# A change to a kernel

A Trainium2 kernel in Tile for eight cores. Each change is traced through the code before it is run; then its result is given, and at the end why.

## The inputs

From the reference program:

~~~python
kernel_name = 'mk_adaln_ffn_d1_seqx_r2_6159af'
~~~

The reference program's inputs, by name, type and shape, before any split over the cores:

~~~text
x: bfloat16 [4, 1024, 1024]
fside_BxSxS_0: bfloat16 [4, 1024, 1024]
cond_512: bfloat16 [4, 256]
L0_cond_w: bfloat16 [1024]
L0_cond_u: bfloat16 [1024]
L0_ffn_workspace: bfloat16 [16, 1024]
L0_ffn_compete_w: bfloat16 [16, 1024]
L0_ffn_compete_b: bfloat16 [16]
L0_ffn_write_w: bfloat16 [1024, 1024]
L0_ffn_write_b: bfloat16 [1024]
L0_ffn_in_proj_w: bfloat16 [3072, 1024]
L0_ffn_in_proj_b: bfloat16 [3072]
L0_ffn_out_proj_w: bfloat16 [1024, 1024]
L0_ffn_out_proj_b: bfloat16 [1024]
L0_ffn_ig_w: bfloat16 [1, 1024]
L0_ffn_ig_b: bfloat16 [1]
L0_ffn_norm_pre_w: bfloat16 [1024]
L0_ffn_norm_post_w: bfloat16 [1024]
~~~

## The kernel

This version passes the check below. Lines that stand in the diff are not repeated here, as marked.

~~~python
import numpy as np
from concourse import bass, mybir
from concourse.libnrt import (
    PhysicalAddress,
    get_dma_mask_from_physical,
    logical_to_physical_core_id,
)
BF = mybir.dt.bfloat16
F32 = mybir.dt.float32
A = mybir.AluOpType
AF = mybir.ActivationFunctionType
AX = mybir.AxisListType
ENG = mybir.EngineType
G = 2
NB = G // 2
TL = 1024 // G
NT = TL // 128
# ... lines 18 to 23 stand in the diff
        "x": (bax, None, None),
        "fside_BxSxS_0": (bax, None, None),
        "cond_512": (bax, None),
        "L0_ffn_write_w": (("core_a", "core_b", "hbm"), None),
        "L0_ffn_out_proj_w": (None, ("core_a", "core_b", "hbm")),
    }
def _phys(arm, r):
    lg0 = arm.logical - arm.logical % 8
    return logical_to_physical_core_id(lg0 + r, arm.node_id_4 & 1, trn_type="TRN2")
def group_send(tc, cc, sem, moves):
    for arm in tc.SwitchCoreId([ENG.Pool], n=256):
        r = arm.logical % 8
        g0 = r - r % G
        per = 16 // G
        taken = 0
        ts = []
        for m in range(G):
            pd = _phys(arm, g0 + m)
            pa = PhysicalAddress.from_phys(pd)
            free = get_dma_mask_from_physical(arm.pa.phys, pd) & ~taken
            es = [e for e in range(16) if free >> e & 1][:per]
            assert len(es) == per
            mask = sum(1 << e for e in es)
            taken |= mask
            pieces = [
                ([bass.Src(s)], [bass.Dst(d, rid=pa.rid, pnc=pa.pnc, write_sem=sem.sem)])
                for s, d in moves(r, m)
            ]
            ts.append(bass.RemoteDMATransfer(dma_engine_mask=mask, pieces=pieces))
        cc.remote_dma_fused(ts)
def kernel(tc, ins, outs):
    nc = tc.nc
    out = outs[0]
    x, ks = ins["x"], ins["fside_BxSxS_0"]
    V, S, P, T, Y = nc.vector, nc.scalar, nc.gpsimd, nc.tensor, nc.sync
    pid = Y.partition_id()
    h = pid % G
    eye = nc.inline_tensor(np.eye(128, dtype=np.float32), name="c_eye")
    p = np.arange(128)
    sel8 = np.zeros((128, 8), np.float32); sel8[p, (p // 16) % 4] = 1.0
    smask = np.zeros((128, 16), np.float32); smask[p, p % 16] = 1.0
    jcol = ((p // 16) % 4 + 1).astype(np.float32)[:, None]
    consts = nc.inline_tensor(np.concatenate([sel8, smask, jcol], 1), name="c_misc")
    from contextlib import ExitStack
    es = ExitStack()
    with es:
        es.enter_context(nc.allow_low_precision(reason="bf16 operands, fp32 accumulation"))
        pp = es.enter_context(tc.sbuf_pool(name="pp", bufs=1))
        ps = es.enter_context(tc.psum_pool(name="ps", bufs=2))
        eyef = pp.tile([128, 128], F32, name="eyef")
        cst = pp.tile([128, 25], F32, name="cst")
        P.dma_start(out=eyef[:], in_=eye[:, :])
        P.dma_start(out=cst[:], in_=consts[:, :])
        idb = pp.tile([128, 128], BF, name="idb")
        V.tensor_copy(idb[:], eyef[:])
        NV = 2 * CL + 48
        vrow = pp.tile([64, 128], BF, name="vrow")
        cview = lambda a: a.rearrange("(c p) -> c p", p=128)
        Y.dma_start(out=vrow[0:CL, :], in_=cview(ins["L0_cond_w"][bass.ds(h * (CL * 128), CL * 128)]))
        Y.dma_start(out=vrow[CL:2 * CL, :], in_=cview(ins["L0_cond_u"][bass.ds(h * (CL * 128), CL * 128)]))
        condb = pp.tile([128, NB, 256], BF, name="condb")
        for lb in range(NB):
            Y.dma_start(out=condb[:, lb, :], in_=ins["cond_512"][lb:lb + 1, :].partition_broadcast(128) if False else ins["cond_512"][lb:lb + 1, :].broadcast_to([128, 256]))
        es1 = es.enter_context(ExitStack())
        s1 = es1.enter_context(tc.sbuf_pool(name="s1", bufs=2))
        wsh = s1.tile([128, 4, D], BF, name="wsh", bufs=1)
        Y.dma_start(out=wsh[:, 0, :], in_=ins["L0_ffn_write_w"][:, :])
        Y.dma_start(out=wsh[:, 1, :], in_=ins["L0_ffn_in_proj_w"][bass.ds(pid * 128 + D, 128), :])
        Y.dma_start(out=wsh[:, 2, :], in_=ins["L0_ffn_in_proj_w"][bass.ds(pid * 128 + 2 * D, 128), :])
        Y.dma_start(out=wsh[:, 3, :].rearrange("p (t j) -> p t j", t=8),
                    in_=ins["L0_ffn_out_proj_w"].rearrange("(t p) j -> p t j", p=128))
        kn, xn = [], []
        HC = max(CL // 2, 1)
        for lb in range(NB):
            kt = s1.tile([128, 8, CL * 128], BF, name=f"kn{lb}", bufs=1)
            xt = s1.tile([128, 8, CL * 128], BF, name=f"xn{lb}", bufs=1)
            for c0 in range(0, CL, HC):
                w_ = HC * 128
                for t_, src in ((kt, ks), (xt, x)):
                    Y.dma_start(out=t_[:, :, c0 * 128:c0 * 128 + w_],
                                in_=src[lb].rearrange("(t p) c -> p t c", p=128)[:, :, bass.ds(h * (CL * 128) + c0 * 128, w_)])
            kn.append(kt); xn.append(xt)
# ... lines 106 to 120 stand in the diff
        epsb = pp.tile([128, 4], F32, name="epsb")
        for i, val in enumerate((1e-6, 1e-8, -1e-8, 0.0)):
            V.memset(epsb[:, i:i + 1], val)
        EPS6, E8, NE8 = epsb[:, 0:1], epsb[:, 1:2], epsb[:, 2:3]
        tsum = pp.tile([128, NB], F32, name="tsum")
        V.reduce_sum(tsum[:], condb[:], axis=AX.X)
        S.activation(tsum[:], tsum[:], AF.Tanh, scale=0.5)
        tf = pp.tile([128, NB], F32, name="tf")
        V.tensor_scalar(tf[:], tsum[:], 0.5, 0.5, A.mult, A.add)
        hfac = pp.tile([128, NB], F32, name="hfac")
        V.tensor_scalar(hfac[:], tf[:], 0.5, 0.5, A.mult, A.add)
        gfac = pp.tile([128, NB], F32, name="gfac")
        V.tensor_scalar(gfac[:], tf[:], 0.1, 0.4, A.mult, A.add)
        ew = pp.tile([128, CL], F32, name="ew")
        S.activation(ew[:], vc1[:, 0:CL], AF.Exp)
        S.activation(ew[:], ew[:], AF.Exp, scale=-1.0)
        dec = pp.tile([128, NB, CL], F32, name="dec")
        for lb in range(NB):
            V.tensor_scalar(dec[:, lb, :], ew[:], hfac[:, lb:lb + 1], None, A.mult)
        dec2 = pp.tile([128, NB, CL], F32, name="dec2")
        V.tensor_tensor(dec2[:], dec[:], dec[:], A.mult)
        um = pp.tile([128, CL], F32, name="um")
        V.tensor_scalar(um[:], vc1[:, CL:2 * CL], -1.0, 30.0, A.mult, A.add)
        dg = pp.tile([128, NB, CL, 128], BF, name="dg")
        for lb in range(NB):
            for c in range(CL):
                V.tensor_scalar(dg[:, lb, c, :], eyef[:], dec[:, lb, c:c + 1], None, A.mult)
        wts = wsh
        wta = [pp.tile([128, 8, D], BF, name=f"wta{i}") for i in range(4)]
        xT0 = [pp.tile([128, 8, TL], BF, name=f"xT0_{lb}") for lb in range(NB)]
        pall = [[pp.tile([128, KC, D], BF, name=f"pall{ly}_{lb}") for lb in range(NB)] for ly in range(2)]
        vall = [[pp.tile([128, G, 8], F32, name=f"vall{ly}_{lb}") for lb in range(NB)] for ly in range(2)]
        gat = [[nc.dram_tensor(f"gat{lb}_{t}", [7, 128, D], BF) for t in range(NT)] for lb in range(NB)]
        vown = [[pp.tile([128, KC, 8], F32, name=f"vown{ly}_{lb}") for lb in range(NB)] for ly in range(2)]
        so = [g[:, :, :] for l in gat for g in l] + [t[:] for t in wta] + [t[:] for t in xT0] + [t[:] for l in pall + vall + vown for t in l]
        nsem = 4 + NB * CL + 2 * NB + NB * NT
        cc = es.enter_context(tc.collective(replica_groups=[list(range(8))], shared_outs=so, sems=nsem))
        sems = list(cc.sems)
        wsem = sems[0:4]
        xsem = sems[4:4 + NB * CL]
# ... lines 161 to 167 stand in the diff
            inc = cc.remote_dma_broadcast_einops(wta[i][:], wts[:, i, :], remote_sem=wsem[i], repeat="R p f -> S p R f")
            cc.wait_inc(wsem[i], inc, acquire=[wta[i][:]])
        def parity(ap):
            return ap.rearrange("p (t two) -> p two t", two=2)
        st = {}
# ... lines 173 to 179 stand in the diff
            S.copy(kv[:], parity(tp[:]))
            ek = s1.tile([128, 2, 512], BF, name="ek")
            V.tensor_scalar(ek[:], kv[:], 30.0, None, A.min)
            act0.append(S.activation(ek[:], ek[:], AF.Exp))
            ekv = s1.tile([128, 2, 512], BF, name="ekv")
            V.tensor_tensor(ekv[:], ek[:], kv[:], A.mult)
            eu = s1.tile([128, 2, 512], BF, name="eu", bufs=NA)
            V.tensor_scalar(eu[:], kv[:], um[:, c:c + 1], None, A.min)
# ... lines 188 to 197 stand in the diff
            st[lb, c] = [ek, ekv, eu, euv, th]
        def wkv_scan(lb, c):
            ek, ekv = st[lb, c][:2]
            d2 = dec2[:, lb, c:c + 1].to_broadcast([128, 512])
# ... lines 202 to 214 stand in the diff
                V.memset(bw[:, 512:513], 0.0)
                V.tensor_tensor_scan(bw[:, 0:512][:, ::-1], d2, zb[:, ::-1], 0.0, A.mult, A.add)
                res.append((fw, bw))
            st[lb, c].append(res)
# ... lines 219 to 225 stand in the diff
            T.matmul(nd[:, 1, :], dgc, bw[:, 1:513], start=True, stop=False)
            T.matmul(nd[:, 1, :], idb[:], fw[:, 1:513], start=False, stop=False)
            T.matmul(nd[:, 1, :], idb[:], eloc[:, 1, :], start=False, stop=True)
            return nd
        def wkv_out(lb, c):
            _, _, eu, euv, th, _ = st[lb, c]
            den = wkv_sum(lb, c, 0, eu)
            num = wkv_sum(lb, c, 1, euv)
            dn = s1.tile([128, 2, 512], F32, name="dn", bufs=1)
            S.activation(dn[:], den[:], AF.Relu, bias=NE8)
            S.activation(dn[:], dn[:], AF.Ln, bias=E8)
            rd = s1.tile([128, 2, 512], BF, name="rd")
            S.activation(rd[:], dn[:], AF.Exp, scale=-1.0)
            wt = s1.tile([128, 2, 512], BF, name="wt")
# ... lines 240 to 265 stand in the diff
        npre, npost, wb, bq, bk, bv = (vc[:, 8 * i:8 * i + 8] for i in range(6))
        bqb = pp.tile([128, 8], BF, name="bqb")
        V.tensor_copy(bqb[:], bq)
        ones_r = pp.tile([1, 128], BF, name="ones_r")
# ... lines 270 to 279 stand in the diff
        V.tensor_copy(cw8[:], cwT[:].unsqueeze(2).to_broadcast([128, 8, 8, 16]))
        wsb = []
        for lb in range(NB):
            w_ = pp.tile([128, 8, 16], F32, name=f"wsb{lb}")
            V.tensor_tensor(w_[:], tpc[:, 128:256].rearrange("p (c s) -> p c s", c=8), wb.unsqueeze(2).to_broadcast([128, 8, 16]), A.add)
            wsb.append(w_)
        KB = [pp.tile([128, 8, 32], BF, name=f"KB{lb}") for lb in range(NB)]
        VB = [pp.tile([128, 8, 32], BF, name=f"VB{lb}") for lb in range(NB)]
        for t_ in KB + VB:
            V.memset(t_[:], 0.0)
# ... lines 290 to 358 stand in the diff
            V.tensor_scalar(ng[:], g8[:, 0:1], -1.0, None, A.mult)
            z4 = wk_.tile([128, 4], F32, name="z4")
            zs = wk_.tile([128, 1], F32, name="zs")
            S.activation(z4[:], g8[:, 0:4], AF.Exp, bias=ng[:], accum_out=zs[:])
            rz = wk_.tile([128, 1], F32, name="rz")
            V.reciprocal(rz[:], zs[:])
            C = wk_.tile([128, KC, 16], BF, name="C")
            for kc in range(KC):
                vo = vo_[:, kc, :]
                cnt = wk_.tile([128, 1], F32, name="cnt")
                c4 = wk_.tile([128, 4], F32, name="c4")
                V.tensor_scalar(c4[:], vo[:, 0:4], g8[:, 3:4], None, A.is_ge, A.add, accum_out=cnt[:])
                eo = wk_.tile([128, 1], F32, name="eo")
                S.activation(eo[:], vo[:, 0:1], AF.Exp, bias=ng[:])
                sl = wk_.tile([128, 1], F32, name="sl")
# ... lines 374 to 397 stand in the diff
            wsn = wk_.tile([128, 8, 16], F32, name="wsn")
            V.tensor_tensor(wsn[:], yw[:], rw[:].unsqueeze(1).to_broadcast([128, 8, 16]), A.mult)
            wsq = wk_.tile([128, 8, 16], BF, name="wsq")
            V.tensor_tensor(wsq[:], wsn[:], npost.unsqueeze(2).to_broadcast([128, 8, 16]), A.mult)
            if not final:
                V.tensor_tensor(wsn[:], wsn[:], npost.unsqueeze(2).to_broadcast([128, 8, 16]), A.mult)
                V.tensor_tensor(wsb[lb][:], wsn[:], wb.unsqueeze(2).to_broadcast([128, 8, 16]), A.add)
            kk = big(1, wsq)
            for q_ in range(2):
                pr = slice(64 * q_, 64 * q_ + 64)
# ... lines 408 to 484 stand in the diff
                g_ = gat[lb][t]
                sm_ = gsem[lb * NT + t]
                for arm in tc.SwitchCoreId([ENG.Pool], n=256):
                    r = arm.logical % 8
                    p0 = _phys(arm, 0)
                    if r:
                        pa = PhysicalAddress.from_phys(p0)
                        cc.remote_dma(g_[r - 1], fo[lb][t][:], remote_sem=sm_, pid=pa.pnc, routing_id=pa.rid,
                                      dma_engine_mask=get_dma_mask_from_physical(arm.pa.phys, p0))
# ... lines 494 to 502 stand in the diff
~~~

## The check

Each version is built for the chip and then run in the instruction-level simulator with its race detector on. The run must end, and the outputs must be finite and agree with the reference within bounds. A version can fail by a data race, a semaphore race, a deadlock, NaN or inf, wrong values, a read of memory that it has not written, or a refusal by the build. The simulator fills memory that was never written with NaN and refuses most reads of bytes that still belong to an earlier tile. Tile gives a tile its slot at its first write; tiles of one tag take their slots in the order in which the code first writes them, while other ready work may be reordered; a deadlock over slots is found when the kernel is built.

## Change 1, to the kernel above

~~~diff
--- before.py
+++ after.py
@@ -18,6 +18,7 @@
 CL = 8 // G
 KC = G // 2
 D = 1024
+SMB = 1
 def input_shard_spec():
     bax = ("core_a", "core_b") if G == 2 else "core_a"
     return {
@@ -106,15 +107,15 @@
         for i, nm in enumerate(["L0_ffn_norm_pre_w", "L0_ffn_norm_post_w", "L0_ffn_write_b"]):
             Y.dma_start(out=vrow[2 * CL + 8 * i:2 * CL + 8 * i + 8, :], in_=cview(ins[nm]))
         Y.dma_start(out=vrow[2 * CL + 24:2 * CL + 48, :], in_=cview(ins["L0_ffn_in_proj_b"]))
-        cwn = pp.tile([16, D], BF, name="cwn")
-        wsn0 = pp.tile([16, D], BF, name="wsn0")
-        Y.dma_start(out=cwn[:], in_=ins["L0_ffn_compete_w"][:, :])
-        Y.dma_start(out=wsn0[:], in_=ins["L0_ffn_workspace"][:, :])
-        bo = pp.tile([1, D], BF, name="bo")
-        Y.dma_start(out=bo[:], in_=ins["L0_ffn_out_proj_b"].rearrange("(o d) -> o d", o=1))
+        rows = pp.tile([128, D], BF, name="rows")
+        Y.dma_start(out=rows[0:16, :], in_=ins["L0_ffn_compete_w"][:, :])
+        Y.dma_start(out=rows[32:48, :], in_=ins["L0_ffn_workspace"][:, :])
+        Y.dma_start(out=rows[64:65, :], in_=ins["L0_ffn_out_proj_b"].rearrange("(o d) -> o d", o=1))
         npb = pp.tile([128, D], BF, name="npb")
         Y.dma_start(out=npb[:], in_=ins["L0_ffn_norm_post_w"].rearrange("(o d) -> o d", o=1).broadcast_to([128, D]))
-        tpv = ps.tile([128, 1024], BF, name="tp")
+        wq = pp.tile([128, 8, D], BF, name="wq")
+        Y.dma_start(out=wq[:], in_=ins["L0_ffn_in_proj_w"][0:D, :].rearrange("(c p) d -> p c d", p=128))
+        tpv = ps.tile([128, 1024], BF, name="tp", bufs=2)
         T.transpose(tpv[:, 0:2 * CL], vrow[0:2 * CL, :], idb[0:2 * CL, 0:2 * CL])
         vc1 = pp.tile([128, 2 * CL], F32, name="vc1")
         V.tensor_copy(vc1[:], tpv[:, 0:2 * CL])
@@ -161,7 +162,7 @@
         psem = sems[4 + NB * CL:4 + NB * CL + 2 * NB]
         gsem = sems[4 + NB * CL + 2 * NB:]
         def weight_T(i):
-            tp = ps.tile([128, 1024], BF, name="tp")
+            tp = ps.tile([128, 1024], BF, name="tp", bufs=2)
             for c in range(8):
                 T.transpose(tp[:, c * 128:c * 128 + 128], wsh[:, i, c * 128:c * 128 + 128], idb[:])
             (V.tensor_copy if i % 2 else S.copy)(wts[:, i, :], tp[:])
@@ -173,7 +174,7 @@
         act0 = []
         NA = NB * CL
         def wkv_prep(lb, c):
-            tp = ps.tile([128, 1024], BF, name="tp")
+            tp = ps.tile([128, 1024], BF, name="tp", bufs=2)
             for t in range(8):
                 T.transpose(tp[:, t * 128:t * 128 + 128], kn[lb][:, t, c * 128:c * 128 + 128], idb[:])
             kv = s1.tile([128, 2, 512], BF, name="kv")
@@ -188,10 +189,10 @@
             act0.append(S.activation(eu[:], eu[:], AF.Exp, bias=vc1[:, CL + c:CL + c + 1]))
             euv = s1.tile([128, 2, 512], BF, name="euv", bufs=NA)
             P.tensor_tensor(euv[:], eu[:], kv[:], A.mult)
-            tx = ps.tile([128, 1024], BF, name="tp")
+            tx = ps.tile([128, 1024], BF, name="tp", bufs=2)
             for t in range(8):
                 T.transpose(tx[:, t * 128:t * 128 + 128], xn[lb][:, t, c * 128:c * 128 + 128], idb[:])
-            tf_ = s1.tile([128, 2, 512], F32, name="tf_")
+            tf_ = s1.tile([128, 2, 512], F32, name="tf_", bufs=1)
             act0.append(S.activation(tf_[:], parity(tx[:]), AF.Tanh, scale=0.5))
             th = s1.tile([128, 2, 512], BF, name="th", bufs=NA)
             V.tensor_scalar(th[:], tf_[:], 1.0, None, A.add)
@@ -202,13 +203,13 @@
             dgc = dg[:, lb, c, :]
             res = []
             for q_, e in (("k", ek), ("n", ekv)):
-                zf = ps.tile([128, 512], F32, name="sm")
+                zf = ps.tile([128, 512], F32, name="sm", bufs=SMB)
                 T.matmul(zf[:], idb[:], e[:, 1, :], start=True, stop=False)
                 T.matmul(zf[:], dgc, e[:, 0, :], start=False, stop=True)
                 fw = s1.tile([128, 514], BF, name=f"fw{q_}", bufs=2)
                 V.memset(fw[:, 0:1], 0.0)
                 V.tensor_tensor_scan(fw[:, 1:513], d2, zf[:], 0.0, A.mult, A.add)
-                zb = ps.tile([128, 512], F32, name="sm")
+                zb = ps.tile([128, 512], F32, name="sm", bufs=SMB)
                 T.matmul(zb[:], idb[:], e[:, 0, :], start=True, stop=False)
                 T.matmul(zb[:], dgc, e[:, 1, :], start=False, stop=True)
                 bw = s1.tile([128, 514], BF, name=f"bw{q_}", bufs=2)
@@ -219,7 +220,7 @@
         def wkv_sum(lb, c, q_, eloc):
             fw, bw = st[lb, c][5][q_]
             dgc = dg[:, lb, c, :]
-            nd = ps.tile([128, 2, 512], F32, name="acc")
+            nd = ps.tile([128, 2, 512], F32, name="acc", bufs=2)
             T.matmul(nd[:, 0, :], dgc, fw[:, 0:512], start=True, stop=False)
             T.matmul(nd[:, 0, :], idb[:], bw[:, 0:512], start=False, stop=False)
             T.matmul(nd[:, 0, :], idb[:], eloc[:, 0, :], start=False, stop=True)
@@ -240,26 +241,34 @@
             P.tensor_tensor(wt[:], th[:], rd[:], A.mult)
             xc = s1.tile([128, 1024], BF, name="xc", bufs=CL if NB == 1 else 4)
             V.scalar_tensor_tensor(parity(xc[:]), num[:], gfac[:, lb:lb + 1], wt[:], A.mult, A.mult)
+            st[lb, c].append(xc)
+        def x_send(lb, c):
+            xc = st[lb, c][6]
             def moves(r, m):
                 return [(xc[:, m * TL:(m + 1) * TL], xT0[lb][:, (r % G) * CL + c, :])]
             group_send(tc, cc, xsem[lb * CL + c], moves)
-        for i in range(4):
-            weight_T(i)
-        for lb in range(NB):
-            for c in range(CL):
-                wkv_prep(lb, c)
-        nosync = mybir.DependencyInfo(mybir.DependencyClass.NoSync, mybir.DependencyReason.DATA)
-        late = S.preload_act_table_set("natural_log_exp_and_others")
-        for a_ in act0:
-            tc.add_manual_dep(late.ins, a_.ins.name, nosync, reason="one table switch")
-        es.enter_context(tc.issue_after(late.ins))
-        for lb in range(NB):
-            for c in range(CL):
+        with tc.manual_schedule(engines={ENG.Pool}):
+            for i in range(4):
+                weight_T(i)
+            for lb in range(NB):
+                for c in range(CL):
+                    wkv_prep(lb, c)
+            nosync = mybir.DependencyInfo(mybir.DependencyClass.NoSync, mybir.DependencyReason.DATA)
+            late = S.preload_act_table_set("natural_log_exp_and_others")
+            for a_ in act0:
+                tc.add_manual_dep(late.ins, a_.ins.name, nosync, reason="one table switch")
+            es.enter_context(tc.issue_after(late.ins))
+            todo = [(lb, c) for lb in range(NB) for c in range(CL)]
+            for i, (lb, c) in enumerate(todo):
                 wkv_scan(lb, c)
                 wkv_out(lb, c)
+                if i:
+                    x_send(*todo[i - 1])
+            x_send(*todo[-1])
+        for lb in range(NB):
             for c in range(CL):
                 cc.wait_inc(xsem[lb * CL + c], 16, acquire=[xT0[lb][:]])
-        tpv2 = ps.tile([128, 1024], BF, name="tp")
+        tpv2 = ps.tile([128, 1024], BF, name="tp", bufs=2)
         T.transpose(tpv2[:, 0:NV], vrow[0:NV, :], idb[0:NV, 0:NV])
         vc = pp.tile([128, 48], F32, name="vc")
         V.tensor_copy(vc[:], tpv2[:, 2 * CL:NV])
@@ -270,10 +279,10 @@
         V.memset(ones_r[:], 1.0)
         onesm = pp.tile([128, 128], BF, name="onesm")
         V.memset(onesm[:], 1.0)
-        tpc = ps.tile([128, 1024], BF, name="tp")
+        tpc = ps.tile([128, 1024], BF, name="tp", bufs=2)
         for c in range(8):
-            T.transpose(tpc[:, c * 16:c * 16 + 16], cwn[:, c * 128:c * 128 + 128], idb[0:16, 0:16])
-            T.transpose(tpc[:, 128 + c * 16:128 + c * 16 + 16], wsn0[:, c * 128:c * 128 + 128], idb[0:16, 0:16])
+            T.transpose(tpc[:, c * 16:c * 16 + 16], rows[0:16, c * 128:c * 128 + 128], idb[0:16, 0:16])
+            T.transpose(tpc[:, 128 + c * 16:128 + c * 16 + 16], rows[32:48, c * 128:c * 128 + 128], idb[32:48, 32:48])
         cwT = pp.tile([128, 8, 16], F32, name="cwT")
         V.tensor_tensor(cwT[:], tpc[:, 0:128].rearrange("p (c s) -> p c s", c=8), npre.unsqueeze(2).to_broadcast([128, 8, 16]), A.mult)
         cw8 = pp.tile([128, 8, 8, 16], BF, name="cw8")
@@ -290,69 +299,70 @@
         es1.close()
         p2 = es.enter_context(tc.sbuf_pool(name="p2", bufs=1, reuse_waits="tile"))
         wk_ = es.enter_context(tc.sbuf_pool(name="wk", bufs=2, reuse_waits="tile"))
-        wq = p2.tile([128, 8, D], BF, name="wq")
-        Y.dma_start(out=wq[:], in_=ins["L0_ffn_in_proj_w"][0:D, :].rearrange("(c p) d -> p c d", p=128))
-        xnat0 = [p2.tile([128, NT, D], BF, name=f"xnat0_{lb}") for lb in range(NB)]
-        for lb in range(NB):
-            for t in range(NT):
-                tp = ps.tile([128, 1024], BF, name="tp")
-                for c in range(8):
-                    T.transpose(tp[:, c * 128:c * 128 + 128], xT0[lb][:, c, t * 128:t * 128 + 128], idb[:])
-                (V.tensor_copy if t % 2 else S.copy)(xnat0[lb][:, t, :], tp[:])
-        xown = [p2.tile([128, NT, D], BF, name=f"xown{lb}") for lb in range(NB)]
-        for lb in range(NB):
-            Y.dma_start(out=xown[lb][:], in_=x[lb][bass.ds(h * TL, TL), :].rearrange("(t p) d -> p t d", p=128))
+        xnat0 = [p2.tile([128, NT, D], BF, name=f"xnat_{lb}") for lb in range(NB)]
+        xT1 = [p2.tile([128, 8, TL], BF, name=f"xT1_{lb}") for lb in range(NB)]
+        xnat1 = [p2.tile([128, NT, D], BF, name=f"xnat1_{lb}") for lb in range(NB)]
+        fo = [[p2.tile([128, D], BF, name=f"fo{lb}_{t}") for t in range(NT)] for lb in range(NB)]
         def rstd_of(ssum, n, out_name, inv=1.0 / D):
             r_ = wk_.tile([128, n], F32, name=out_name)
             S.activation(r_[:], ssum, AF.Ln, scale=inv, bias=EPS6)
             S.activation(r_[:], r_[:], AF.Exp, scale=-0.5)
             return r_
-        def layer(ly, lb, xT, xnat, final):
-            lg = ps.tile([128, NT, 128], F32, name="sm")
-            for t in range(NT):
-                for c in range(8):
-                    T.matmul(lg[:, t, :], xT[:, c, t * 128:t * 128 + 128], cw8[:, c, :, :].rearrange("p a s -> p (a s)"), start=(c == 0), stop=(c == 7))
-            ss = wk_.tile([128, NT], F32, name="ss")
-            junk = wk_.tile([128, D], BF, name="junk")
-            for t in range(NT):
-                S.activation(junk[:], xnat[:, t, :], AF.Square, accum_out=ss[:, t:t + 1])
+        L = {}
+        def logits(ly, lb, t, xT):
+            if t == 0:
+                L[ly, lb] = ps.tile([128, NT, 128], F32, name="lg", bufs=1)
+            for c in range(8):
+                T.matmul(L[ly, lb][:, t, :], xT[:, c, t * 128:t * 128 + 128], cw8[:, c, :, :].rearrange("p a s -> p (a s)"), start=(c == 0), stop=(c == 7))
+        def route(ly, lb, xnat, ss):
+            lg = L[ly, lb]
             rs = rstd_of(ss[:], NT, "rs")
             lgn = wk_.tile([128, NT, 128], F32, name="lgn")
             V.tensor_tensor(lgn[:], lg[:], rs[:].unsqueeze(2).to_broadcast([128, NT, 128]), A.mult)
-            lt = ps.tile([128, TL], F32, name="sm")
+            lt = ps.tile([128, TL], F32, name="sm", bufs=SMB)
             for t in range(NT):
                 T.transpose(lt[:, t * 128:t * 128 + 128], lgn[:, t, :], eyef[:])
             v8 = wk_.tile([128, 8], F32, name="v8")
             V.max(v8[:], lt[:])
+            nm = wk_.tile([128, 1], F32, name="nm")
+            V.tensor_scalar(nm[:], v8[:, 0:1], -1.0, None, A.mult)
             vj = wk_.tile([128, 1], F32, name="vj")
             j8 = wk_.tile([128, 8], F32, name="j8")
             V.scalar_tensor_tensor(j8[:], v8[:], 1.0, cst[:, 0:8], A.mult, A.mult, accum_out=vj[:])
-            nm = wk_.tile([128, 1], F32, name="nm")
-            V.tensor_scalar(nm[:], v8[:, 0:1], -1.0, None, A.mult)
             e_ = wk_.tile([64, TL], F32, name="e_")
             S.activation(e_[:], lt[0:64, :], AF.Exp, bias=nm[0:64, :])
             W = wk_.tile([64, TL], BF, name="W")
             V.scalar_tensor_tensor(W[:], lt[0:64, :], vj[0:64, :], e_[:], A.is_ge, A.mult)
-            tw = ps.tile([128, 1024], BF, name="tp")
+            tw = ps.tile([128, 1024], BF, name="tp", bufs=2)
             for t in range(NT):
                 T.transpose(tw[:, t * 64:t * 64 + 64], W[:, t * 128:t * 128 + 128], idb[0:64, 0:64])
             WT = wk_.tile([128, NT, 64], BF, name="WT")
             V.tensor_copy(WT[:], tw[:, 0:NT * 64].rearrange("p (t s) -> p t s", t=NT))
-            pm = ps.tile([64, 2, 512], F32, name="acc")
-            for hf in range(2):
-                for t in range(NT):
-                    T.matmul(pm[:, hf, :], WT[:, t, :], xnat[:, t, hf * 512:hf * 512 + 512], start=(t == 0), stop=(t == NT - 1))
-            pb = wk_.tile([64, D], BF, name="pb")
-            V.tensor_copy(pb[:, 0:512], pm[:, 0, :])
-            S.copy(pb[:, 512:1024], pm[:, 1, :])
+            pm = ps.tile([128, 512], F32, name="sm", bufs=SMB)
+            for t in range(NT):
+                for hf in range(2):
+                    T.matmul(pm[hf * 64:hf * 64 + 64, :], WT[:, t, :], xnat[:, t, hf * 512:hf * 512 + 512], start=(t == 0), stop=(t == NT - 1), tile_position=(0, 64 * hf))
+            pb = wk_.tile([128, 512], BF, name="pb")
+            V.tensor_copy(pb[:], pm[:])
             pa_, va_, vo_ = pall[ly][lb], vall[ly][lb], vown[ly][lb]
             def moves(r, m):
                 me = r % G
-                return [(pb[:], pa_[(me % 2) * 64:(me % 2) * 64 + 64, me // 2, :]),
+                rw_ = slice((me % 2) * 64, (me % 2) * 64 + 64)
+                return [(pb[0:64, :], pa_[rw_, me // 2, 0:512]),
+                        (pb[64:128, :], pa_[rw_, me // 2, 512:1024]),
                         (v8[:], va_[:, me, :]),
-                        (v8[0:64, :], vo_[(me % 2) * 64:(me % 2) * 64 + 64, me // 2, :])]
+                        (v8[0:64, :], vo_[rw_, me // 2, :])]
             group_send(tc, cc, psem[ly * NB + lb], moves)
             cc.wait_inc(psem[ly * NB + lb], 16, acquire=[pa_[:], va_[:], vo_[:]])
+        def big(i, rhs):
+            o_ = ps.tile([128, 8, 16], F32, name="sm", bufs=SMB)
+            for j in range(8):
+                for c in range(8):
+                    T.matmul(o_[:, j, :], wta[i][:, j, c * 128:c * 128 + 128], rhs[:, c, :], start=(c == 0), stop=(c == 7))
+            return o_
+        def workspace(ly, lb):
+            final = ly == 1
+            pa_, va_, vo_ = pall[ly][lb], vall[ly][lb], vown[ly][lb]
             g8 = wk_.tile([128, 8], F32, name="g8")
             V.max(g8[:], va_[:].rearrange("p m v -> p (m v)"))
             ng = wk_.tile([128, 1], F32, name="ng")
@@ -374,24 +384,18 @@
                 V.tensor_scalar(sl[:], cnt[:], cst[:, 24:25], rz[:], A.is_equal, A.mult)
                 V.tensor_tensor(sl[:], sl[:], eo[:], A.mult)
                 V.tensor_scalar(C[:, kc, :], cst[:, 8:24], sl[:], None, A.mult)
-            wx = ps.tile([128, 8, 16], F32, name="sm")
+            wx = ps.tile([128, 8, 16], F32, name="sm", bufs=SMB)
             for c in range(8):
                 for kc in range(KC):
                     T.matmul(wx[:, c, :], pa_[:, kc, c * 128:c * 128 + 128], C[:, kc, :], start=(kc == 0), stop=(kc == KC - 1))
             wxb = wk_.tile([128, 8, 16], BF, name="wxb")
             V.tensor_copy(wxb[:], wx[:])
-            def big(i, rhs):
-                o_ = ps.tile([128, 8, 16], F32, name="sm")
-                for j in range(8):
-                    for c in range(8):
-                        T.matmul(o_[:, j, :], wta[i][:, j, c * 128:c * 128 + 128], rhs[:, c, :], start=(c == 0), stop=(c == 7))
-                return o_
             wr = big(0, wxb)
             yw = wk_.tile([128, 8, 16], F32, name="yw")
             V.tensor_tensor(yw[:], wr[:], wsb[lb][:], A.add)
             sqw = wk_.tile([128, 8, 16], BF, name="sqw")
             V.tensor_tensor(sqw[:], yw[:], yw[:], A.mult)
-            sw = ps.tile([128, 16], F32, name="sm")
+            sw = ps.tile([128, 16], F32, name="sm", bufs=SMB)
             for c in range(8):
                 T.matmul(sw[:], onesm[:], sqw[:, c, :], start=(c == 0), stop=(c == 7))
             rw = rstd_of(sw[:], 16, "rw")
@@ -408,77 +412,112 @@
                 V.tensor_tensor(KB[lb][pr, :, 16 * q_:16 * q_ + 16], kk[pr, :, :], bk[pr, :].unsqueeze(2).to_broadcast([64, 8, 16]), A.add)
             Mb = wk_.tile([128, 8, 256], BF, name="Mb")
             for c2 in range(2):
-                mp = ps.tile([128, 4, 256], F32, name="acc")
+                mp = ps.tile([128, 4, 256], F32, name="acc", bufs=2)
                 for c in range(4):
                     for j in range(8):
                         T.matmul(mp[:, c, j * 32:j * 32 + 32], wq[:, j, (c2 * 4 + c) * 128:(c2 * 4 + c) * 128 + 128], KB[lb][:, j, :], start=True, stop=True)
                 (V.tensor_copy if c2 else S.copy)(Mb[:, c2 * 4:c2 * 4 + 4, :], mp[:])
-            sbp = ps.tile([1, 256], F32, name="sm")
+            sbp = ps.tile([1, 256], F32, name="sm", bufs=SMB)
             for j in range(8):
                 T.matmul(sbp[:, j * 32:j * 32 + 32], bqb[:, j:j + 1], KB[lb][:, j, :], start=True, stop=True)
             sbr = wk_.tile([1, 256], BF, name="sbr")
             V.tensor_copy(sbr[:], sbp[:])
+            return wsq, Mb, sbr
+        def values(lb, wsq):
             vv = big(2, wsq)
             for q_ in range(2):
                 pr = slice(64 * q_, 64 * q_ + 64)
                 V.tensor_tensor(VB[lb][pr, :, 16 * q_:16 * q_ + 16], vv[pr, :, :], bv[pr, :].unsqueeze(2).to_broadcast([64, 8, 16]), A.add)
             Nb = wk_.tile([128, 2, D], BF, name="Nb")
             for g2 in range(2):
-                np_ = ps.tile([128, 2, 512], F32, name="acc")
+                np_ = ps.tile([128, 2, 512], F32, name="acc", bufs=2)
                 for hf in range(2):
                     for j4 in range(4):
                         j = g2 * 4 + j4
                         T.matmul(np_[32 * j4:32 * j4 + 32, hf, :], VB[lb][:, j, :], wta[3][:, j, hf * 512:hf * 512 + 512], start=True, stop=True, tile_position=(0, 32 * j4))
                 (V.tensor_copy if g2 else S.copy)(Nb[:, g2, :], np_[:].rearrange("p a f -> p (a f)"))
+            return Nb
+        def scores(t2, xT, Mb, sbr):
+            sc = ps.tile([128, 2, 256], F32, name="sm", bufs=SMB)
+            for i in range(2):
+                t = t2 * 2 + i
+                T.matmul(sc[:, i, :], ones_r[:], sbr[:], start=True, stop=False)
+                for c in range(8):
+                    T.matmul(sc[:, i, :], xT[:, c, t * 128:t * 128 + 128], Mb[:, c, :], start=False, stop=(c == 7))
+            sc3 = sc[:].rearrange("p t (h s) -> p (t h) s", s=16)
+            mx = wk_.tile([128, 32], F32, name="mx")
+            V.reduce_max(mx[:], sc3, axis=AX.X)
+            sh = wk_.tile([128, 32, 16], F32, name="sh")
+            V.tensor_tensor(sh[:], sc3, mx[:].unsqueeze(2).to_broadcast([128, 32, 16]), A.subtract)
+            ex = wk_.tile([128, 32, 16], BF, name="ex")
+            S.activation(ex[:], sh[:], AF.Exp, scale=0.125)
+            zz = wk_.tile([128, 32], F32, name="zz")
+            V.reduce_sum(zz[:], ex[:], axis=AX.X)
+            rzz = wk_.tile([128, 32], F32, name="rzz")
+            V.reciprocal(rzz[:], zz[:])
+            at = wk_.tile([128, 32, 16], BF, name="at")
+            P.tensor_tensor(at[:], ex[:], rzz[:].unsqueeze(2).to_broadcast([128, 32, 16]), A.mult)
+            return at
+        def attend(t, at, xnat, Nb):
+            ta = ps.tile([128, 1024], BF, name="tp", bufs=2)
+            for k2 in range(2):
+                T.transpose(ta[:, k2 * 128:k2 * 128 + 128], at[:].rearrange("p h s -> p (h s)")[:, (t % 2) * 256 + k2 * 128:(t % 2) * 256 + k2 * 128 + 128], idb[:])
+            aT = wk_.tile([128, 2, 128], BF, name="aT")
+            V.tensor_copy(aT[:], ta[:, 0:256].rearrange("p (k t) -> p k t", k=2))
+            ob = ps.tile([128, 2, 512], F32, name="acc", bufs=2)
+            for hf in range(2):
+                fs = slice(hf * 512, hf * 512 + 512)
+                T.matmul(ob[:, hf, :], onesm[64:65, :], rows[64:65, fs], start=True, stop=False)
+                T.matmul(ob[:, hf, :], idb[:], xnat[:, t, fs], start=False, stop=False)
+                for k2 in range(2):
+                    T.matmul(ob[:, hf, :], aT[:, k2, :], Nb[:, k2, fs], start=False, stop=(k2 == 1))
+            so_ = wk_.tile([128, 1], F32, name="so_")
+            jk = wk_.tile([128, D], BF, name="jk")
+            obf = ob[:].rearrange("p a f -> p (a f)")
+            S.activation(jk[:], obf, AF.Square, accum_out=so_[:])
+            ro = rstd_of(so_[:], 1, "ro")
+            return obf, ro
+        def layer(ly, lb, xT, xnat, ss, first, second):
+            route(ly, lb, xnat, ss)
+            wsq, Mb, sbr = workspace(ly, lb)
+            ats = [scores(0, xT, Mb, sbr)]
+            Nb = values(lb, wsq)
+            for t2 in range(1, NT // 2):
+                ats.append(scores(t2, xT, Mb, sbr))
             for t in range(NT):
-                ts_ = slice(t * 128, t * 128 + 128)
-                sc = ps.tile([128, 256], F32, name="sm")
-                T.matmul(sc[:], ones_r[:], sbr[:], start=True, stop=False)
+                first(t, *attend(t, ats[t // 2], xnat, Nb))
+                if t:
+                    second(t - 1)
+            second(NT - 1)
+        ss = [[wk_.tile([128, NT], F32, name=f"ss{ly}_{lb}", bufs=1) for lb in range(NB)] for ly in range(2)]
+        for lb in range(NB):
+            for t in range(NT):
+                tp = ps.tile([128, 1024], BF, name="tp", bufs=2)
                 for c in range(8):
-                    T.matmul(sc[:], xT[:, c, ts_], Mb[:, c, :], start=False, stop=(c == 7))
-                sc3 = sc[:].rearrange("p (h s) -> p h s", s=16)
-                mx = wk_.tile([128, 16], F32, name="mx")
-                V.reduce_max(mx[:], sc3, axis=AX.X)
-                sh = wk_.tile([128, 16, 16], F32, name="sh")
-                V.tensor_tensor(sh[:], sc3, mx[:].unsqueeze(2).to_broadcast([128, 16, 16]), A.subtract)
-                ex = wk_.tile([128, 16, 16], BF, name="ex")
-                S.activation(ex[:], sh[:], AF.Exp, scale=0.125)
-                zz = wk_.tile([128, 16], F32, name="zz")
-                V.reduce_sum(zz[:], ex[:], axis=AX.X)
-                rzz = wk_.tile([128, 16], F32, name="rzz")
-                V.reciprocal(rzz[:], zz[:])
-                at = wk_.tile([128, 16, 16], BF, name="at")
-                P.tensor_tensor(at[:], ex[:], rzz[:].unsqueeze(2).to_broadcast([128, 16, 16]), A.mult)
-                ta = ps.tile([128, 1024], BF, name="tp")
-                for k2 in range(2):
-                    T.transpose(ta[:, k2 * 128:k2 * 128 + 128], at[:].rearrange("p h s -> p (h s)")[:, k2 * 128:k2 * 128 + 128], idb[:])
-                aT = wk_.tile([128, 2, 128], BF, name="aT")
-                V.tensor_copy(aT[:], ta[:, 0:256].rearrange("p (k t) -> p k t", k=2))
-                ob = ps.tile([128, 2, 512], F32, name="acc")
-                for hf in range(2):
-                    fs = slice(hf * 512, hf * 512 + 512)
-                    T.matmul(ob[:, hf, :], ones_r[:], bo[:, fs], start=True, stop=False)
-                    T.matmul(ob[:, hf, :], idb[:], xnat[:, t, fs], start=False, stop=False)
-                    for k2 in range(2):
-                        T.matmul(ob[:, hf, :], aT[:, k2, :], Nb[:, k2, fs], start=False, stop=(k2 == 1))
-                so_ = wk_.tile([128, 1], F32, name="so_")
-                jk = wk_.tile([128, D], BF, name="jk")
-                obf = ob[:].rearrange("p a f -> p (a f)")
-                S.activation(jk[:], obf, AF.Square, accum_out=so_[:])
-                ro = rstd_of(so_[:], 1, "ro")
-                yield t, obf, ro
-        xT1 = [p2.tile([128, 8, TL], BF, name=f"xT1_{lb}") for lb in range(NB)]
-        xnat1 = [p2.tile([128, NT, D], BF, name=f"xnat1_{lb}") for lb in range(NB)]
-        for lb in range(NB):
-            for t, o_, ro in layer(0, lb, xT0[lb], xnat0[lb], False):
+                    T.transpose(tp[:, c * 128:c * 128 + 128], xT0[lb][:, c, t * 128:t * 128 + 128], idb[:])
+                junk = wk_.tile([128, D], BF, name="junk")
+                S.activation(junk[:], tp[:], AF.Square, accum_out=ss[0][lb][:, t:t + 1])
+                V.tensor_copy(xnat0[lb][:, t, :], tp[:])
+                logits(0, lb, t, xT0[lb])
+        def ends1(lb):
+            def first(t, o_, ro):
                 V.scalar_tensor_tensor(xnat1[lb][:, t, :], o_, ro[:], npb[:], A.mult, A.mult)
-                tp = ps.tile([128, 1024], BF, name="tp")
+            def second(t):
+                tp = ps.tile([128, 1024], BF, name="tp", bufs=2)
                 for c in range(8):
                     T.transpose(tp[:, c * 128:c * 128 + 128], xnat1[lb][:, t, c * 128:c * 128 + 128], idb[:])
-                S.copy(xT1[lb][:, :, t * 128:t * 128 + 128], tp[:].rearrange("p (c t) -> p c t", c=8))
-        fo = [[p2.tile([128, D], BF, name=f"fo{lb}_{t}") for t in range(NT)] for lb in range(NB)]
-        for lb in range(NB):
-            for t, o_, ro in layer(1, lb, xT1[lb], xnat1[lb], True):
+                V.tensor_copy(xT1[lb][:, :, t * 128:t * 128 + 128], tp[:].rearrange("p (c t) -> p c t", c=8))
+                junk = wk_.tile([128, D], BF, name="junk")
+                S.activation(junk[:], xnat1[lb][:, t, :], AF.Square, accum_out=ss[1][lb][:, t:t + 1])
+                logits(1, lb, t, xT1[lb])
+            return first, second
+        for lb in range(NB):
+            layer(0, lb, xT0[lb], xnat0[lb], ss[0][lb], *ends1(lb))
+        xown = [p2.tile([128, NT, D], BF, name=f"xnat_{lb}") for lb in range(NB)]
+        for lb in range(NB):
+            Y.dma_start(out=xown[lb][:], in_=x[lb][bass.ds(h * TL, TL), :].rearrange("(t p) d -> p t d", p=128))
+        def ends2(lb):
+            def first(t, o_, ro):
                 y2 = wk_.tile([128, D], BF, name="y2")
                 V.scalar_tensor_tensor(y2[:], o_, ro[:], npb[:], A.mult, A.mult)
                 V.tensor_tensor(fo[lb][t][:], y2[:], xown[lb][:, t, :], A.add)
@@ -494,9 +533,14 @@
                     else:
                         tot = sum(bin(get_dma_mask_from_physical(_phys(arm, q), p0)).count("1") for q in range(1, 8))
                         cc.wait_inc(sm_, tot, acquire=[g_[:, :, :]])
-        ov = out.rearrange("(q l) (m t p) d -> l t (q m) p d", l=NB, m=G, t=NT)
+            return first, lambda t: None
+        for lb in range(NB):
+            layer(1, lb, xT1[lb], xnat1[lb], ss[1][lb], *ends2(lb))
+        ov = out.rearrange("(q l) (m t p) d -> l t q m p d", l=NB, m=G, t=NT)
         with tc.If(pid == 0):
             for lb in range(NB):
                 for t in range(NT):
-                    Y.dma_start(out=ov[lb, t, 1:8], in_=gat[lb][t][:, :, :])
-                    Y.dma_start(out=ov[lb, t, 0], in_=fo[lb][t][:])
+                    Y.dma_start(out=ov[lb, t, 0, 1:G], in_=gat[lb][t][0:G - 1, :, :])
+                    for q in range(1, 8 // G):
+                        Y.dma_start(out=ov[lb, t, q], in_=gat[lb][t][q * G - 1:(q + 1) * G - 1, :, :])
+                    Y.dma_start(out=ov[lb, t, 0, 0], in_=fo[lb][t][:])
~~~

### Trace

1. Hunks in order.
   - `SMB = 1` is added.
   - `cwn`, `wsn0` and `bo` become partitions 0–15, 32–47 and 64 of one `rows` tile. `wq` moves into `pp`.
   - PSUM tags `tp` and `acc` get explicit `bufs=2`, and `sm` gets `SMB`. `tf_` gets one buffer.
   - `x_send` is split from `wkv_out` and sent one trip late, inside `manual_schedule` for Pool. The `xsem` waits follow the block.
   - `tpc` is transposed from `rows`.
   - The layer is split into `logits`, `route`, `workspace`, `values`, `scores` and `attend`. There is a new tag `lg`, `pm` becomes one bank with column tiles, and `pb` becomes [128, 512].
   - The bias matmul reads `onesm[64:65, :]` and `rows[64:65, fs]`.
   - `xown` shares tag `xnat_0` with `xnat0`.
   - The output view is split into q and m.

2. Constants: G=2, so NB=1, TL=512, NT=4, CL=4, KC=1, NA=4.

3. PSUM space. `tp` is 1024 bf16 = 2 KiB, two slots, 2 banks. `acc` is 4 KiB, two slots, 4 banks. `sm` takes 1 bank. `lg` is 4·128·4 = 2 KiB, 1 bank. The sum is 8 of 8, so it fits.

4. SBUF while `s1` is open.
   - The printed `pp` tiles come to roughly 104 KiB: `wta` 64, `wq` 16, `xT0` 8, `pall` 4, and `npb`, `rows` and `cw8` 2 each, plus small tiles.
   - `s1`: `wsh`, `kn` and `xn` take 24, `kv`/`ek`/`ekv` 12, `eu`/`euv`/`th` 24, `tf_` 4, `fw`/`bw` about 8, `dn`/`rd`/`wt` 12 and `xc` 8, together about 92 KiB.
   - About 196 KiB stands against roughly 208 usable, which the Trainium skill's SBUF page gives. No refusal is visible here.

5. Does one `sm` slot deadlock?
   - In `wkv_scan`, `zf` is read by its scan before `zb` is first written, and that scan needs nothing from `zb`.
   - In `route`, `lt` feeds `v8`, `e_` and `W`. `pm` needs `WT`, which needs `W`, so it comes after every reader of `lt`.
   - In `workspace`, `wx` is drained to `wxb`, `wr` to `yw`, `sw` to `rw`, `kk` to `KB` and `sbp` to `sbr`, each before the next first write.
   - `sc` is drained by `mx` and `sh`, then `vv` by `VB`. No later tile is needed to free an earlier one, so no cycle forms.

6. Does `acc` or `tp` stall? `first(t, ...)` drains `ob` for t before `attend(t+1)`, and `second(t-1)` needs only `xnat1`, already written. `at` has two slots, and `ats` holds exactly NT//2 = 2 tiles. `L[1, 0]` is first written in `second(0)`, after `lgn` of layer 0 has read the only `lg` slot. These close.

7. Pool order. Four `euv` operations come first, then wt0, wt1, send0, wt2, send1, wt3, send2, send3. `xc` has `CL` = 4 slots, so no send must precede a later `xc`. Whatever wait `weight_T` puts on Pool follows that core's own broadcast. The `xsem` waits follow all sends. No cycle is seen.

8. `pm` groups. At t=0, hf=0 starts on partitions 0–63 and hf=1 on 64–127, in one bank. The zero region is bank × quadrants written, so the second `start` clears only quadrants 2 and 3. The tiles are (0,0) and (0,64): column tiles, which may share a bank on disjoint partitions. t=3 stops both. `pb[0:64]` and `pb[64:128]` then go to column halves 0:512 and 512:1024 of `pa_`. The wait stays at 16, and the passing code used 16 for both one-piece and three-piece transfers, so a fourth piece does not alter the count.

9. `sc` and `lg` hold several groups in one bank, but each group finishes before the next `start`; clearing bits leaves finished data intact.

10. `xown` in the slot of `xnat0`. The last readers of `xnat0` are the layer 0 `attend` matmuls; the `xown` DMA is written after `layer(0, ...)`, and layer 1 reads `xnat1`. Tile orders the reuse.

11. Output indices. For q=0, m=1: `gat[0:1]`, one rank. For q=1: `gat[1:3]`, ranks 2 and 3. For q=3: `gat[5:7]`. Rank 0 comes from `fo`. Each element is named once.

12. `rows` reads: 0:16, 32:48 and 64:65 are exactly the partitions the DMAs write. `onesm[64:65]` is set to 1.0 by the whole-tile memset. `idb[32:48, 32:48]` is an identity block. So values and initialisation are right.

13. Which PE rows do the two transposes in the `tpc` loop use, and where do they write?
    - c=0: `rows[0:16, 0:128]` contracts over partitions 0–15, the 32-row tile at row 0, and writes `tpc[:, 0:16]`.
    - Next, `rows[32:48, 0:128]` contracts over partitions 32–47, the row tile at row 32, and writes `tpc[:, 128:144]`.
    - c=4: row tile 0 writes columns 64–79 and row tile 32 writes 192–207. c=7: columns 112–127 and 240–255.
    - `tpc` is 128 partitions × 2 KiB, one bank, and both outputs cover all four quadrants.

14. Does anything order these pairs? Both are TensorE instructions on one PSUM tile, so Tile leaves them in queue order only. The loop has no other instruction between them. The PSUM page of the Trainium skill says different row tiles may not access one bank at the same time, that software must synchronise them, and that two such writes into one bank × quadrant raise a collision. Disjoint columns do not help, since the rule goes by bank × quadrant. In the earlier code `cwn` and `wsn0` both started at partition 0, one row tile, so queue order sufficed. Here it does not: sixteen transposes alternate between row tiles with no wait. The finding is a PSUM bank conflict.

15. Is the bias matmul the same case? Row tile 64 with K=1 writes `ob[:, hf, :]`, then `idb` with K=128 uses all rows, row group 64 among them. That is not two disjoint row tiles of one tiling mode. It is less suspect than step 13.

16. Weighing. Space, slots, Pool order, accumulation groups and indices close. The `tpc` loop puts row tiles 0 and 32 into one bank with only queue order, on every schedule, and before the layers begin. The forecast is that the race detector reports the PSUM conflict there. The doubt is whether the check models concurrency between row tiles; if it does not, the version would probably pass.

Verdict before the run: it fails with a data race (chance of passing: 25 in 100).

### Result

The version failed with a data race.

~~~text
concourse.bass_interp.WorkerRaceCondition: Worker process crashed during simulation: 2 (exit code 1), 3 (exit code 1), 4 (exit code 1), 5 (exit code 1), 6 (exit code 1), 8 (exit code 1)
Worker 2 raised bass_rust.PsumBankConflict: PSUM bank conflict (core 1): PE WRITE(tp_1603) and the earlier PE WRITE(tp_1603) both use PSUM bank 0, partitions 0-31, and nothing orders them: the earlier instruction is PE instruction #262 and engine PE is only synchronized with PE instructions through #256. PSUM collision: two Tensor Engine matmuls from different row tiles (stationary operands at SBUF partitions 0 and 32, tiling mode 32x128) write the same PSUM bank quadrant (partitions 0-127 and 0-127) without ordering. The PE array runs different row tiles of one tiling mode concurrently; on tr [cut]
Prior Instruction I-1604 :  PE Matmult wait:S[DVE_88]>=59 out=[dt.bfloat16@tp_1603_set:[[1024, 128], [1, 16]]] in=[dt.bfloat16@idb_106_set:[[128, 16], [1, 16]], dt.bfloat16@rows_131_set:[[1024, 16], [1, 128]]] start_tensor_calc=True stop_tensor_calc=True is_transpose=True tile_size=(32, 128) tile_position=(0, 0) ldweights=False  layer=timed_kernel
Current Instruction I-1605 :  PE Matmult out=[dt.bfloat16@tp_1603_set+128:[[1024, 128], [1, 16]]] in=[dt.bfloat16@idb_106_set+4128:[[128, 16], [1, 16]], dt.bfloat16@rows_131_set+32768:[[1024, 16], [1, 128]]] start_tensor_calc=True stop_tensor_calc=True is_transpose=True tile_size=(32, 128) tile_position=(32, 0) ldweights=False  layer=timed_kernel
Prior Instruction Traceback:
File "kernel.py", line 284, in kernel
T.transpose(tpc[:, c * 16:c * 16 + 16], rows[0:16, c * 128:c * 128 + 128], idb[0:16, 0:16])
~~~

## Trying a fix

Steps 13 and 14 found this fault. I-1604 (PE #262, `tile_position=(0, 0)`) and I-1605 (`(32, 0)`, output `+128`) are the c=0 pair writing `tp_1603`, bank 0; PE is synchronised only through #256. Here each row tile gets its own PSUM tile.

~~~diff
--- before.py
+++ after.py
@@ -281,7 +281,8 @@
         V.memset(onesm[:], 1.0)
         tpc = ps.tile([128, 1024], BF, name="tp", bufs=2)
+        tpw = ps.tile([128, 1024], BF, name="tp", bufs=2)
         for c in range(8):
             T.transpose(tpc[:, c * 16:c * 16 + 16], rows[0:16, c * 128:c * 128 + 128], idb[0:16, 0:16])
-            T.transpose(tpc[:, 128 + c * 16:128 + c * 16 + 16], rows[32:48, c * 128:c * 128 + 128], idb[32:48, 32:48])
+            T.transpose(tpw[:, c * 16:c * 16 + 16], rows[32:48, c * 128:c * 128 + 128], idb[32:48, 32:48])
         cwT = pp.tile([128, 8, 16], F32, name="cwT")
         V.tensor_tensor(cwT[:], tpc[:, 0:128].rearrange("p (c s) -> p c s", c=8), npre.unsqueeze(2).to_broadcast([128, 8, 16]), A.mult)
@@ -291,5 +292,5 @@
         for lb in range(NB):
             w_ = pp.tile([128, 8, 16], F32, name=f"wsb{lb}")
-            V.tensor_tensor(w_[:], tpc[:, 128:256].rearrange("p (c s) -> p c s", c=8), wb.unsqueeze(2).to_broadcast([128, 8, 16]), A.add)
+            V.tensor_tensor(w_[:], tpw[:, 0:128].rearrange("p (c s) -> p c s", c=8), wb.unsqueeze(2).to_broadcast([128, 8, 16]), A.add)
             wsb.append(w_)
         KB = [pp.tile([128, 8, 32], BF, name=f"KB{lb}") for lb in range(NB)]
~~~

`tpc` and `tpw` live together in the two `tp` slots, so row tiles 0 and 32 write different banks; the total stays 8 banks. `tpv2` is drained to `vc` without either, and `cwT` and `wsb` free both slots, so no cycle forms. The bias matmul meets only full-row matmuls in its bank. The main risk is a fault in the rewritten layers or sends that the early stop hid. Chance of passing: 80 in 100.

The patched version passed the check.

The run confirms that the change passes once row tiles 0 and 32 write separate PSUM tiles; the patched version was not run on a chip. The patch cures the fault and keeps the packing into `rows`. It gives up one free `tp` slot: `tpc` and `tpw` hold both, so the next `tp` tile waits for a reader of one to finish. In the printed code no other back-to-back writes put two row tiles of one tiling mode into one bank.

## Why change 1 failed

The deciding rule, in the PSUM page of the Trainium skill, is that different row tiles may not access one PSUM bank at the same time, and that software must order them. Before the change `cwn` and `wsn0` both began at partition 0, so both transposes used one row tile and queue order was enough. A chip would likely fail too: the page reports a collision error or silently wrong sums for such writes, measured on trn2.

The trace in hindsight. The forecast was right, and steps 13 and 14 decided it. Step 7's Pool order is incomplete: the code writes the four broadcasts of `weight_T` before the `euv` operations that the step puts first. Its "Whatever wait `weight_T` puts on Pool" was left open; by default `cc.wait_inc` holds no engine, so that care was unneeded. The doubt in step 16, whether the check models concurrent row tiles, is settled: it does. The patched version leaves step 15's bias matmul on `rows[64:65, fs]` as it was and passes, so the check accepts it.

To carry over. When separate small tensors are packed into one tile at partitions 0, 32, 64 or 96, check which row tile each transpose or matmul operand now uses, and whether two TensorE writes from different row tiles share a PSUM bank and quadrant with only queue order between them.
